# A change to a kernel

A Trainium2 kernel in raw Bass. Each change is traced through the code before it is run; then its result is given, and at the end why.

## The inputs

From the reference program:

~~~python
kernel_name = 'mk_early_fusion_d1_tok_img256_r4_0d6dc0'
~~~

The reference program's inputs, by name, type and shape:

~~~text
x: float32 [2, 64, 128, 64]
txt: float32 [2, 128, 64]
L0_tok_W: float32 [64, 1152]
L0_attn_W_qkv: float32 [64, 192]
L0_attn_b_qkv: float32 [192]
L0_attn_W_out: float32 [64, 64]
L0_attn_b_out: float32 [64]
L0_ffn_ln1_w: float32 [64]
L0_ffn_ln2_w: float32 [64]
L0_ffn_wq: float32 [64, 64]
L0_ffn_wk: float32 [32, 64]
L0_ffn_wv: float32 [32, 64]
L0_ffn_wo: float32 [64, 64]
L0_ffn_router_w: float32 [8, 64]
L0_ffn_w1: float32 [8, 170, 64]
L0_ffn_w2: float32 [8, 64, 170]
L0_ffn_w3: float32 [8, 170, 64]
~~~

## The kernel

This version passes the check below. Parts that the changes do not touch are left out, as marked.

~~~python
from contextlib import ExitStack
import concourse.bass as bass
from concourse import mybir
F32 = mybir.dt.float32
F32R = mybir.dt.float32r
BF16 = mybir.dt.bfloat16
U32 = mybir.dt.uint32
ALU = mybir.AluOpType
ACT = mybir.ActivationFunctionType
AX = mybir.AxisListType
P = 128
B, C, T, V = 2, 64, 128, 64
PATCH, STRIDE = 16, 8
NBLK = T // STRIDE + 1
NPATCH = T // STRIDE
NF = 2 * (PATCH // 2 + 1)
RUN = 4
TOK = V * NPATCH
TXT = 128
L = TOK + TXT
TILES = L // P
GT = 3
GROUPS = TILES // GT
NG = B * GROUPS
NT = B * TILES
GW = GT * P
NH, NKV, HD = 4, 2, 16
NE, HID = 8, 170
NCH = NE * HID
PAIRS = NE // 2
CUT = (0, 114, 226, 340)
CHUNKS = PAIRS * 3
HIDP = 114
WCOLS = 2 * NCH + NE
LN_SCALE = 2.0 ** 40
LN2_20 = 20 * 0.6931471805599453
NEG = -1e30
PRING = 4
def chunk(c):
    return (c // 3) * 2 * HID + CUT[c % 3], CUT[c % 3 + 1] - CUT[c % 3]
def s1_units(tile):
    n = (tile % TILES + 1) * P
    return [(h, k, min(512, n - k), k + 512 >= n) for k in range(0, n, 512) for h in range(NH)]
def s1_chunks(tile):
    return -(-(tile % TILES + 1) * P // 512)
def wave(groups, stages):
    return [(stages[k], groups[s - k]) for s in range(len(groups) + len(stages) - 1)
            for k in reversed(range(len(stages))) if 0 <= s - k < len(groups)]
def merged(main, side):
    order = [((i + 0.5) / len(main), 0, item) for i, item in enumerate(main)]
    order += [((i + 0.5) / len(side), 1, item) for i, item in enumerate(side)]
    return [item for _, _, item in sorted(order, key=lambda x: x[:2])]
def maxima_items(tiles):
    items, waiting = [], []
    for t in tiles:
        units = len(s1_units(t))
        for i in range(units):
            items.append(("max", t, i))
            if i == units // 2 and waiting:
                items.append(("max_row", waiting.pop()))
        waiting.append(t)
    return items + [("max_row", t) for t in waiting]
def attention_items(n, side):
    steps = GT * (n % GROUPS) + GT
    items = []
    for j in range(steps):
        items += [("score", n, j, h) for h in range(NH)]
        if j:
            items.append(("weigh", n, j - 1))
    items += [("weigh", n, steps - 1), ("y_copy", n), ("y_turn", n)]
    return merged(items, side)
def plan():
    g = [list(range(GROUPS * b, GROUPS * b + GROUPS)) for b in range(B)]
    stages_a = ["a_stats", "a_norm", "a_qkv", "a_sums", "a_kv"]
    stages_b = ["b_out", "b_norm", "b_turn", "b_qkv", "b_rope", "b_split", "b_qk"]
    stages_w = ["w_turn", "w_out", "w_norm", "w_split", "w_route"]
    tiles = [list(range(GT * n, GT * n + GT)) for n in range(NG)]
    order = [("tokens", 0)] + wave(g[0], stages_a) + [("kv", 0), ("tokens", 1)] + wave(g[0], stages_b)
    order += maxima_items(tiles[0])
    side = wave(g[1], stages_a) + [("kv", 1)] + wave(g[1], stages_b)
    first = attention_items(0, maxima_items(tiles[1])) + attention_items(1, maxima_items(tiles[2])) + attention_items(2, [])
    order += merged(first, side)
    order += maxima_items(tiles[3])
    order += attention_items(3, maxima_items(tiles[4])) + attention_items(4, maxima_items(tiles[5]))
    order += attention_items(5, wave(g[0], stages_w))
    return order + wave(g[1], stages_w)
def build(nc, x, txt, w_tok, qkv_w, qkv_b, w_vT, out_w, out_b, ln1, ln2, w_ffn, woT, routerT, w1T, w3T, w2T, dft, consts, out):
    with ExitStack() as ctx:
        def sb(name, shape, dt=F32):
            return ctx.enter_context(nc.sbuf_tensor(name, shape, dt))
        def sem(name):
            return ctx.enter_context(nc.semaphore(name))
        X = sb("X", [P, B, NBLK, RUN, V])
# ... lines 94 to 98 left out
        WR = work[:, 0:WCOLS]
        cut = lambda first, k, pat, **kw: work[:, first * GT * C:(first + 2 * k) * GT * C].rearrange(pat, s=2, c=C, **kw)
        SQ = cut(0, 1, "p (s t c) -> p s t c", t=GT)
        QK2 = cut(2, 2, "p (s t a c) -> p s t a c", t=GT, a=2)
        Q4 = cut(6, 1, "p (s t c) -> p s t c", t=GT)
        KK = cut(8, 2, "p (s t a c) -> p s t a c", t=GT, a=2)
        Q2 = cut(12, 1, "p (s t c) -> p s t c", t=GT)
        HN = cut(14, 1, "p (s t c) -> p s t c", t=GT)
        WH = sb("WH", [P, WCOLS], F32R)
        WL = sb("WL", [P, WCOLS], F32R)
        W2 = sb("W2", [HIDP, CHUNKS, P])
        G = sb("G", [P, 2, RUN, 64])
        dft_sb = sb("dft_sb", [NF, PATCH])
        cst = sb("cst", [P, 128 + 2 * TILES * HD + NE])
        ident = cst[:, 0:128]
# ... lines 114 to 118 left out
        bias = sb("bias", [P, 5])
        b_eps5, b_eps6, b_zero, b_20, b_eps11 = (bias[:, i:i + 1] for i in range(5))
# ... lines 121 to 127 left out
        WVO = sb("WVO", [C + 1, C])
        KVS = sb("KVS", [C, B, C])
        KVST = sb("KVST", [C, B, C])
        KVO = sb("KVO", [C, B, C])
        Wffn = sb("Wffn", [C, P])
        WoT = sb("WoT", [C, C])
        st = sb("st", [P, NG, 64])
        kst = sb("kst", [C, B, 4])
        KVA = sb("KVA", [P, B, C + 1])
        BN = sb("BN", [P, NG, GT, 6])
        MV = sb("MV", [P, NG, GT, 2])
        H = sb("H", [P, NT, C])
        D = sb("D", [P, NT, C])
# ... lines 141 to 146 left out
        RT = sb("RT", [P, 2, 2, GT, 6, HD])
        HL = sb("HL", [P, 2, GT, 6, 4, HD], F32R)
        QT = sb("QT", [P, NH, NT * P], F32R)
        KT = sb("KT", [P, NKV, NT * P], F32R)
        VA = sb("VA", [P, NT, NKV, 32])
        MXC = sb("MXC", [P, NT, NH, 3])
        NM = sb("NM", [P, NT, NH])
        ML = sb("ML", [P, NT, NH, 2], F32R)
        Xf = X[:, :, :, :, :].rearrange("p b k r v -> p (b k r v)")
        PR = Xf[:, 0:PRING * NH * GW].rearrange("p (s h q) -> p s h q", s=PRING, h=NH)
        yo = PRING * NH * GW
        YS = Xf[:, yo:yo + 2 * GW].rearrange("p (s q) -> p s q", s=2)
        YN = Xf[:, yo + 2 * GW:yo + 2 * GW + NT * C].rearrange("p (t h e) -> p t h e", h=NH, e=HD)
        FL = sb("FL", [P, 2, GT, 2, C], F32R)
        FT = sb("FT", [P, NG, GW], F32R)
        RL = sb("RL", [P, NT, NE])
        TOP = sb("TOP", [P, NT, NE])
        IDX = sb("IDX", [P, NT, NE], U32)
        IDF = sb("IDF", [P, NT, 2])
        WA = sb("WA", [P, NT, NE])
        WB = sb("WB", [P, NT, NE])
        SI = Xf[0:HIDP, 0:3 * GW].rearrange("p (s q) -> p s q", s=3)
        HH = Xf[0:HIDP, 3 * GW:6 * GW].rearrange("p (s q) -> p s q", s=3)
        YW = Xf[:, 6 * GW:6 * GW + 3 * NE * C].rearrange("p (s e c) -> p s e c", s=3, e=NE)
        bank = [ctx.enter_context(nc.psum_tensor(f"bank{i}", [P, 512], F32)) for i in range(8)]
        names = """s_x0 s_x1 s_wtok s_cst s_wa s_wf s_w2 s_txt s_out
            g_ready g_done c_bf c_bias c_ones w_split w_small w_rows w2_zero wvo_ready wvo_done bout_zero
# ... lines 174 to 182 left out
        order = plan()
        def follow(stages):
            for kind, *args in order:
                if kind in stages:
                    stages[kind](*args)
        def linker(eng, chain):
            count = [0]
            def link(ins):
                count[0] += 1
                ins.then_inc(chain, 1)
                eng.wait_ge(chain, count[0])
            return link
        def bc(ap, shape):
            return ap.unsqueeze(len(ap.shape)).to_broadcast(shape)
        def tiles(n):
            return slice(GT * n, GT * n + GT)
# ... lines 199 to 216 left out
        def _(po):
# ... lines 218 to 238 left out
            link(po.memset(KT[64:P, :, :].bitcast(F32), 0.0))
            po.memset(KT[64:66, :, :].bitcast(F32), 1.0).then_inc(z["w_rows"], 1)
            po.wait_ge(z["w_rows"], 1)
            def a_sums(n):
                r = st[:, n, 21:27].rearrange("p (t two) -> p t two", two=2)
                q, k = QK2[:, n % 2, :, 0, :], QK2[:, n % 2, :, 1, :]
                po.wait_ge(z["a_sqr"], n + 1)
                po.tensor_tensor(Q4[:, n % 2, :, :], q, q, ALU.mult).then_inc(z["a_q4"], 1)
                po.wait_ge(z["a_r"], n + 1)
                if n >= 2:
                    po.wait_ge(z["a_kv"], n - 1)
                link(po.tensor_tensor(KK[:, n % 2, :, 0, :], k, bc(r[:, :, 1], [P, GT, C]), ALU.mult))
                po.tensor_tensor(KK[:, n % 2, :, 1, :], KK[:, n % 2, :, 0, :], KK[:, n % 2, :, 0, :], ALU.mult).then_inc(z["a_kk"], 1)
# ... lines 252 to 281 left out
            def w_norm(n):
                po.wait_ge(z["w_ss"], n + 1)
                po.tensor_tensor(H[:, tiles(n), :], H[:, tiles(n), :], D[:, tiles(n), :], ALU.add).then_inc(z["w_h"], 1)
            follow({"a_sums": a_sums, "b_rope": b_rope, "max": max_split, "score": causal, "w_norm": w_norm})
            for n in range(NG):
                for r in range(GT):
                    t = GT * n + r
# ... lines 289 to 296 left out
        def _(ac):
# ... lines 298 to 329 left out
            def rsqrt_tiny(dst, src, tmp, rows=P):
                link(ac.activation(tmp, src, ACT.Ln, bias=b_zero[0:rows], scale=LN_SCALE))
                return ac.activation(dst, tmp, ACT.Exp, bias=b_20[0:rows], scale=-0.5)
            def tokens(b):
                ac.wait_ge(z["tok_done"], b + 1)
                for half in range(2):
                    rows = slice(C * half, C * half + C)
                    ac.activation(hfm[rows, :].rearrange("p (v k) -> p v k", k=NPATCH),
                                  bank[6][rows, :].rearrange("p (k v) -> p v k", k=NPATCH), ACT.Copy).then_inc(z["h_fm"], 1)
                ac.wait_ge(z["h_tp"], b + 1)
                ac.activation(H[:, TILES * b:TILES * b + 8, :].rearrange("p (h t) c -> p h t c", h=2),
                              bank[7][:, :].rearrange("p (t h c) -> p h t c", t=4, h=2), ACT.Copy).then_inc(z["h_copied"], 1)
# ... lines 342 to 358 left out
            def a_sums(n):
                ac.wait_ge(z["a_n2"], n + 1)
                rsqrt_tiny(st[:, n, 33:36], st[:, n, 27:30], st[:, n, 30:33]).then_inc(z["a_rq"], 1)
# ... lines 362 to 364 left out
            def kv(b):
                ac.wait_ge(z["p_c"], b + 1)
                rsqrt_tiny(kst[:, b, 2:3], kst[:, b, 0:1], kst[:, b, 1:2], C).then_inc(z["p_rc"], 1)
            def b_out(n):
                ac.wait_ge(z["b_var"], n + 1)
                rsqrt(st[:, n, 18:21], MV[:, n, :, 1], st[:, n, 15:18], 1 + 1e-6, b_eps11).then_inc(z["b_rr"], 1)
                rsqrt(st[:, n, 12:15], MV[:, n, :, 1], st[:, n, 9:12], 1.0, b_eps5).then_inc(z["b_rstd"], 1)
# ... lines 372 to 378 left out
                q = bank[7][:, 0:GT * P].rearrange("p (t c) -> p t c", c=P)
                ac.activation(QKs[:, n % 2, :, :, :].rearrange("p t h e -> p t (h e)"), q[:, :, 0:96], ACT.Copy).then_inc(z["b_qkc"], 1)
                ac.activation(VA[:, tiles(n), :, 0:HD], q[:, :, 96:128].rearrange("p t (v e) -> p t v e", e=HD), ACT.Copy).then_inc(z["b_qkc"], 1)
            def b_qk(n):
                for t in range(GT * n, GT * n + GT):
                    ac.wait_ge(z["b_qt"], t + 1)
                    ac.activation(QT[0:64, :, t * P:t * P + P], bank[6][0:64, :].rearrange("p (h q) -> p h q", h=NH), ACT.Copy).then_inc(z["b_qT"], 1)
            units = [0]
            def score(n, j, h):
                q0 = max(0, P * (j - GT * (n % GROUPS)))
# ... lines 389 to 410 left out
            def w_route(n):
                ac.wait_ge(z["w_lg"], n + 1)
                ac.activation(RL[:, tiles(n), :], RL[:, tiles(n), :], ACT.Exp, bias=b_zero).then_inc(z["w_e"], 1)
            follow({"tokens": tokens, "a_stats": a_stats, "a_norm": a_norm, "a_qkv": a_qkv, "a_sums": a_sums, "a_kv": a_kv,
                    "kv": kv, "b_out": b_out, "b_turn": b_turn, "b_qkv": b_qkv, "b_qk": b_qk, "score": score,
                    "y_copy": y_copy, "w_turn": w_turn, "w_out": w_out, "w_split": w_split, "w_route": w_route})
            u = 0
            for n in range(NG):
                for c in range(CHUNKS):
                    m = chunk(c)[1]
                    ac.wait_ge(z["m_a"], u + 1)
                    if u >= 3:
                        ac.wait_ge(z["m_h"], u - 2)
                    ac.activation(SI[0:m, u % 3, :], bank[u % 2][0:m, 0:GW], ACT.Silu, bias=b_zero[0:m]).then_inc(z["m_s"], 1)
                    u += 1
        @block.vector
        def _(ve):
# ... lines 428 to 446 left out
            ve.tensor_tensor(WL[:, :], WR[:, :], WH[:, :], ALU.subtract).then_inc(z["w_split"], 1)
# ... lines 448 to 463 left out
            def a_norm(n):
                ve.wait_ge(z["a_rstd"], n + 1)
                normalised(n, lambda r: D[:, GT * n + r, :], 12, z["a_xn"])
            def a_sums(n):
                r = st[:, n, 21:27]
                ve.wait_ge(z["a_sqr"], n + 1)
                link(ve.tensor_reduce(st[:, n, 15:21], QK2[:, n % 2, :, :, :].rearrange("p t a c -> p (t a) c"), AX.X, ALU.add))
                link(ve.tensor_scalar(r, st[:, n, 15:21], 1e-7, None, ALU.add))
                ve.reciprocal(r, r).then_inc(z["a_r"], 1)
                ve.wait_ge(z["a_r"], n + 1)
                rq = r.rearrange("p (t two) -> p t two", two=2)[:, :, 0]
                ve.wait_ge(z["a_q4"], n + 1)
                link(ve.tensor_reduce(st[:, n, 27:30], Q4[:, n % 2, :, :], AX.X, ALU.add))
                link(ve.tensor_tensor(st[:, n, 27:30], st[:, n, 27:30], rq, ALU.mult))
                link(ve.tensor_tensor(st[:, n, 27:30], st[:, n, 27:30], rq, ALU.mult))
                ve.tensor_scalar(st[:, n, 27:30], st[:, n, 27:30], 1e-24, None, ALU.max).then_inc(z["a_n2"], 1)
            def a_kv(n):
                b, g = divmod(n, GROUPS)
                rq = st[:, n, 21:27].rearrange("p (t two) -> p t two", two=2)[:, :, 0]
                ve.wait_ge(z["a_rq"], n + 1)
                link(ve.tensor_tensor(st[:, n, 36:39], st[:, n, 33:36], rq, ALU.mult))
                if n >= 2:
                    ve.wait_ge(z["a_q2tp"], n - 1)
                for r in range(GT):
                    ins = ve.tensor_scalar(Q2[:, n % 2, r, :], QK2[:, n % 2, r, 0, :], st[:, n, 36 + r:37 + r], None, ALU.mult)
                ins.then_inc(z["a_q2n"], 1)
                ve.wait_ge(z["a_kv"], n + 1)
                if g == 0:
                    ins = ve.tensor_copy(KVA[:, b, :], bank[7][:, 0:C + 1])
                else:
                    ve.wait_ge(z["a_kvs"], n)
                    ins = ve.tensor_tensor(KVA[:, b, :], KVA[:, b, :], bank[7][:, 0:C + 1], ALU.add)
                ins.then_inc(z["a_kvs"], 1)
            def kv(b):
                ve.wait_ge(z["a_kvs"], GROUPS * (b + 1))
                ve.tensor_scalar(kst[:, b, 0:1], KVA[C:P, b, C:C + 1], 1e-24, None, ALU.max).then_inc(z["p_c"], 1)
                ve.wait_ge(z["p_rc"], b + 1)
                ve.tensor_scalar(KVS[:, b, :], KVA[0:C, b, 0:C], kst[:, b, 2:3], L ** -0.5, ALU.mult, ALU.mult).then_inc(z["p_kvs"], 1)
                ve.wait_ge(z["p_tp"], b + 1)
                ve.tensor_copy(KVST[:, b, :], bank[6][0:C, 0:C]).then_inc(z["p_kvT"], 1)
                ve.wait_ge(z["p_kvo"], b + 1)
                ve.tensor_copy(KVO[:, b, :], bank[7][0:C, 0:C]).then_inc(z["p_kvoS"], 1)
            def b_out(n):
                ve.wait_ge(z["b_o"], n + 1)
                ve.tensor_tensor(H[:, tiles(n), :], H[:, tiles(n), :], bank[7][:, 0:GT * C].rearrange("p (t c) -> p t c", c=C), ALU.add).then_inc(z["b_h1"], 1)
                ve.wait_ge(z["b_h1"], n + 1)
                stats(n, z["b_var"])
# ... lines 511 to 525 left out
                    ve.tensor_copy(HL[:, s, :, 0:NH, 2 + slot, :], HL[:, s, :, 0:NH, 1 - slot, :])
                ve.tensor_copy(HL[:, s, :, NH:6, 2:4, :].rearrange("p t h a e -> p t h (a e)"),
                               HL[:, s, :, NH:6, 0:2, :].rearrange("p t h a e -> p t h (a e)")).then_inc(z["b_hl"], 1)
            def b_qk(n):
                for t in range(GT * n, GT * n + GT):
                    ve.wait_ge(z["b_qt"], t + 1)
                    ve.tensor_copy(KT[0:64, :, t * P:t * P + P], bank[7][0:64, 0:NKV * P].rearrange("p (h q) -> p h q", h=NKV)).then_inc(z["b_kT"], 1)
            unit = [0]
            def row_max(t, i):
                h, k, w, _ = s1_units(t)[i]
                u = unit[0]
                unit[0] += 1
                ve.wait_ge(z["s_done"], u + 1)
                ve.tensor_reduce(MXC[:, t, h, k // 512:k // 512 + 1], bank[u % 2][:, 0:w], AX.X, ALU.max, negate=True).then_inc(z["s_max"], 1)
                if i == len(s1_units(t)) - 1:
                    ve.wait_ge(z["s_max"], unit[0])
                    ve.tensor_reduce(NM[:, t, :], MXC[:, t, :, 0:s1_chunks(t)], AX.X, ALU.min).then_inc(z["s_nm"], 1)
# ... lines 543 to 569 left out
            def w_route(n):
                t3 = tiles(n)
                ve.wait_ge(z["w_r"], n + 1)
                lg = bank[7][:, 0:GT * NE].rearrange("p (t e) -> p t e", e=NE)
                link(ve.tensor_reduce(st[:, n, 52:55], lg, AX.X, ALU.max, negate=True))
                ve.tensor_tensor(RL[:, t3, :], lg, bc(st[:, n, 52:55], [P, GT, NE]), ALU.add).then_inc(z["w_lg"], 1)
                ve.wait_ge(z["w_e"], n + 1)
                ve.tensor_reduce(st[:, n, 55:58], RL[:, t3, :], AX.X, ALU.add)
                for t in range(GT * n, GT * n + GT):
                    ins = ve.max(TOP[:, t, :], RL[:, t, :])
# ... lines 580 to 591 left out
                link(ins)
                link(ve.tensor_tensor(WA[:, t3, :], WA[:, t3, :], WB[:, t3, :], ALU.add))
                ve.tensor_tensor(WA[:, t3, :], WA[:, t3, :], bc(st[:, n, 58:61], [P, GT, NE]), ALU.mult).then_inc(z["w_wt"], 1)
            follow({"a_stats": a_stats, "a_norm": a_norm, "a_sums": a_sums, "a_kv": a_kv, "kv": kv, "b_out": b_out, "b_norm": b_norm,
                    "b_split": b_split, "b_qk": b_qk, "max": row_max, "max_row": max_row, "y_turn": y_turn,
                    "w_out": w_out, "w_norm": w_norm, "w_route": w_route})
            ve.wait_ge(z["w_wt"], NG)
            u = 0
            for n in range(NG):
                for c in range(CHUNKS):
                    m = chunk(c)[1]
                    ve.wait_ge(z["m_s"], u + 1)
                    ve.wait_ge(z["m_b"], u + 1)
                    if u >= 3:
                        ve.wait_ge(z["m_y"], u - 2)
                    ve.tensor_tensor(HH[0:m, u % 3, :], SI[0:m, u % 3, :], bank[2 + u % 2][0:m, 0:GW], ALU.mult).then_inc(z["m_h"], 1)
                    u += 1
                for r in range(GT):
                    t = GT * n + r
                    ve.wait_ge(z["m_y"], CHUNKS * (n + 1))
                    if t >= 3:
                        ve.wait_ge(z["m_tr"], t - 2)
                    ve.tensor_tensor(YW[:, t % 3], bank[4 + r][:, :].rearrange("p (e c) -> p e c", c=C), bc(WA[:, t, :], [P, NE, C]), ALU.mult).then_inc(z["m_yw"], 1)
        @block.tensor
        def _(pe):
            pe.wait_ge(z["s_wtok"], 32)
# ... lines 618 to 628 left out
            def take(i, read, count):
                if i in reader:
                    pe.wait_ge(*reader[i])
                reader[i] = (z[read], count)
                return bank[i]
            def tokens(b):
                pe.wait_ge((z["s_x0"], z["s_x1"])[b], 16 * (2 + 2 * RUN))
                dst = take(6, "h_fm", 2 * b + 2)
                taps = [(j, q) for j in range(2) for q in range(RUN)]
                for i, (j, q) in enumerate(taps):
                    for half in range(2):
                        xs = X[:, b, j:j + NPATCH, q, V // 2 * half:V // 2 * half + V // 2]
                        ins = pe.matmul(dst[C * half:C * half + C, :], G[:, j, q, :], xs, start=(i == 0), stop=(i == 2 * RUN - 1),
                                        tile_position=(0, C * half))
                ins.then_inc(z["tok_done"], 1)
                pe.wait_ge(z["h_fm"], 2 * b + 2)
                dst = take(7, "h_copied", b + 1)
                for t in range(4):
                    ins = pe.transpose(dst[:, P * t:P * t + P], hfm[:, P * t:P * t + P], ident)
                ins.then_inc(z["h_tp"], 1)
# ... lines 649 to 674 left out
                ins.then_inc(z["a_kv"], 1)
                pe.wait_ge(z["a_q2n"], n + 1)
                turn(take(6, "a_q2T", n + 1), lambda r: Q2[:, n % 2, r, :], "a_q2tp")
            def kv(b):
                pe.wait_ge(z["p_kvs"], b + 1)
                pe.transpose(take(6, "p_kvT", b + 1)[0:C, 0:C], KVS[:, b, :], ident[0:C, 0:C]).then_inc(z["p_tp"], 1)
                pe.wait_ge(z["p_kvT"], b + 1)
                pe.matmul(take(7, "p_kvoS", b + 1)[0:C, 0:C], KVST[:, b, :], Wout[:, :], start=True, stop=True).then_inc(z["p_kvo"], 1)
            def b_out(n):
                pe.wait_ge(z["p_kvoS"], n // GROUPS + 1)
                pe.wait_ge(z["a_q2T"], n + 1)
                dst = take(7, "b_h1", n + 1)
                for r in range(GT):
                    o = dst[:, C * r:C * r + C]
                    pe.matmul(o, xnT[:, n, P * r:P * r + P], WVO[:, :], start=True, stop=False)
                    ins = pe.matmul(o, q2T[:, n, P * r:P * r + P], KVO[:, n // GROUPS, :], start=False, stop=True)
                ins.then_inc(z["b_o"], 1)
# ... lines 692 to 697 left out
                for r in range(GT):
                    ins = pe.matmul(dst[:, P * r:P * r + P], hnT[:, n % 2, P * r:P * r + P], Wffn[:, :], start=True, stop=True)
                ins.then_inc(z["b_q"], 1)
            def b_qk(n):
                pe.wait_ge(z["b_hl"], n + 1)
                for t in range(GT * n, GT * n + GT):
                    src = HL[:, n % 2, t % GT].bitcast(F32).rearrange("p h a e -> p h (a e)")
                    dst = take(6, "b_qT", t + 1)
                    for h in range(NH):
                        pe.transpose(dst[0:64, P * h:P * h + P], src[:, h], ident)
                    dst = take(7, "b_kT", t + 1)
                    for h in range(NKV):
                        ins = pe.transpose(dst[0:64, P * h:P * h + P], src[:, NH + h], ident)
                    ins.then_inc(z["b_qt"], 1)
            unit = [0]
            def row_max(t, i):
                b = t // TILES
                h, k, w, diag = s1_units(t)[i]
                u = unit[0]
                unit[0] += 1
                if u == 0:
                    pe.wait_ge(z["c_bf"], 2)
                    pe.wait_ge(z["w_rows"], 1)
                if i == 0:
                    pe.wait_ge(z["b_qT"], t + 1)
                    pe.wait_ge(z["b_kT"], t + 1)
                if u >= 2:
                    pe.wait_ge(z["s_max"], u - 1)
                o = bank[u % 2]
                k0 = b * L + k
                ins = pe.matmul(o[:, 0:w], QT[:, h, t * P:t * P + P], KT[:, h // 2, k0:k0 + w], start=True, stop=not diag)
                if diag:
                    ins = pe.matmul(o[:, w - P:w], identb[:, :], maskb[:, :], start=False, stop=True)
                ins.then_inc(z["s_done"], 1)
# ... lines 732 to 795 left out
                    for w, first in ((WH, True), (WL, False)):
                        ins = pe.matmul(dst[:, NE * r:NE * r + NE], FT[:, n, P * r:P * r + P], w[:, 2 * NCH:WCOLS], start=first, stop=not first)
                ins.then_inc(z["w_r"], 1)
            follow({"tokens": tokens, "a_norm": a_norm, "a_qkv": a_qkv, "a_kv": a_kv, "kv": kv, "b_out": b_out, "b_turn": b_turn,
                    "b_qkv": b_qkv, "b_qk": b_qk, "max": row_max, "max_row": max_row, "score": score, "weigh": weigh, "y_turn": y_turn,
                    "w_turn": w_turn, "w_out": w_out, "w_split": w_split, "w_route": w_route})
            pe.wait_ge(z["s_w2"], 64)
            pe.wait_ge(z["w_lg"], NG)
            def hidden(n, c, u):
                c0, m = chunk(c)
                for k, (base, dst, sem_) in enumerate(((0, bank[u % 2], z["m_a"]), (NCH, bank[2 + u % 2], z["m_b"]))):
                    if u >= 2:
                        pe.wait_ge((z["m_s"], z["m_h"])[k], u - 1)
                    for w, first in ((WH, True), (WL, False)):
                        ins = pe.matmul(dst[0:m, 0:GW], w[:, base + c0:base + c0 + m], FT[:, n, :], start=first, stop=not first)
                    ins.then_inc(sem_, 1)
            def combine(n, c, u):
                m = chunk(c)[1]
                pair, k = divmod(c, 3)
                lo, hi = ((0, C), (0, P), (C, P))[k]
                pe.wait_ge(z["m_h"], u + 1)
                if c == 0 and n:
                    pe.wait_ge(z["m_yw"], GT * n)
                for r in range(GT):
                    ins = pe.matmul(bank[4 + r][:, P * pair + lo:P * pair + hi], HH[0:m, u % 3, P * r:P * r + P], W2[0:m, c, lo:hi],
                                    start=(c == 0), stop=(c == CHUNKS - 1), skip_group_check=True)
                ins.then_inc(z["m_y"], 1)
            todo = [(n, c, CHUNKS * n + c) for n in range(NG) for c in range(CHUNKS)]
            for i, item in enumerate(todo):
                hidden(*item)
                if i:
                    combine(*todo[i - 1])
            combine(*todo[-1])
def kernel(x, txt, L0_tok_W, L0_attn_W_qkv, L0_attn_b_qkv, L0_attn_W_out, L0_attn_b_out, L0_ffn_ln1_w, L0_ffn_ln2_w,
           L0_ffn_wq, L0_ffn_wk, L0_ffn_wv, L0_ffn_wo, L0_ffn_router_w, L0_ffn_w1, L0_ffn_w2, L0_ffn_w3):
    import numpy as np
# ... lines 832 to 839 left out
    consts = np.concatenate([np.eye(P), table(np.cos(angle), np.cos(angle)), table(-np.sin(angle), np.sin(angle)),
                             np.tile(np.arange(NE), (P, 1))], axis=1)
# ... lines 842 to 855 left out
    args = {n: nc.dram_tensor(f"in_{n}", a.shape, F32, kind="ExternalInput").ap() for n, a in arrays.items()}
    out = nc.dram_tensor("out_h", [B, L, C], F32, kind="ExternalOutput").ap()
# ... lines 858 to 861 left out
~~~

## The check

Each version is built for the chip and then run in the instruction-level simulator with its race detector on. The run must end, and the outputs must be finite and agree with the reference within bounds. A version can fail by a data race, a semaphore race, a deadlock, NaN or inf, wrong values, a read of memory that it has not written, or a refusal by the build. The simulator fills memory that was never written with NaN and refuses most reads of bytes that still belong to an earlier tile. The race detector takes semaphore waits and drains, with what follows from them, as order. Queue order serves between TensorE's matmuls and transposes, except in the row-tile case below; on another engine it does not order a compute instruction's write after an earlier compute instruction's read, whatever the distance. It also counts as data races, when nothing orders them, two engines on one PSUM bank and 32-partition quadrant, reads included; two matmuls from different row tiles of one tiling mode into one bank and quadrant; and two Pool instructions in which different Q7 cores both read or both write the same 16 partitions, the cores being counted from each operand's start partition. A wait on an engine's compute instruction covers its earlier compute instructions. Most reads of SBUF or PSUM bytes last written under another tensor's name are refused, padding included.

## Change 1, to the kernel above

~~~diff
--- before.py
+++ after.py
@@ -36,6 +36,9 @@
 LN2_20 = 20 * 0.6931471805599453
 NEG = -1e30
 PRING = 4
+HRING = 4
+MLAG = 2
+SKEW = 3
 def chunk(c):
     return (c // 3) * 2 * HID + CUT[c % 3], CUT[c % 3 + 1] - CUT[c % 3]
 def s1_units(tile):
@@ -43,10 +46,14 @@
     return [(h, k, min(512, n - k), k + 512 >= n) for k in range(0, n, 512) for h in range(NH)]
 def s1_chunks(tile):
     return -(-(tile % TILES + 1) * P // 512)
-def wave(groups, stages):
-    return [(stages[k], groups[s - k]) for s in range(len(groups) + len(stages) - 1)
-            for k in reversed(range(len(stages))) if 0 <= s - k < len(groups)]
+def wave(groups, stages, skew):
+    items = []
+    for s in range(len(stages) + skew * (len(groups) - 1)):
+        items += [(stages[s - skew * i], n) for i, n in enumerate(groups) if 0 <= s - skew * i < len(stages)]
+    return items
 def merged(main, side):
+    if not side:
+        return list(main)
     order = [((i + 0.5) / len(main), 0, item) for i, item in enumerate(main)]
     order += [((i + 0.5) / len(side), 1, item) for i, item in enumerate(side)]
     return [item for _, _, item in sorted(order, key=lambda x: x[:2])]
@@ -66,24 +73,61 @@
     for j in range(steps):
         items += [("score", n, j, h) for h in range(NH)]
         if j:
-            items.append(("weigh", n, j - 1))
+            items.insert(len(items) - 2, ("weigh", n, j - 1))
     items += [("weigh", n, steps - 1), ("y_copy", n), ("y_turn", n)]
     return merged(items, side)
+STAGES_TOKENS = [f"tap{i}" for i in range(2 * RUN)] + ["tok_copy", "tok_turn", "tok_place"]
+STAGES_A = ["a_stats", "a_rstd", "a_norm", "a_turn", "a_xT", "a_qkv", "a_square", "a_r", "a_s4", "a_rq", "a_q2", "a_kv", "a_end"]
+STAGES_KV = ["kv_sum", "kv_rsqrt", "kv_scale", "kv_turn", "kv_T", "kv_out", "kv_end"]
+STAGES_B = ["b_mix", "b_h1", "b_rr", "b_norm", "b_turn", "b_hT", "b_proj", "b_copy", "b_rope", "b_split"] + [
+    f"b_{what}{r}" for r in range(GT) for what in ("qk", "put")]
+STAGES_W = ["w_turn", "w_yT", "w_out", "w_x2", "w_rs", "w_norm", "w_ft", "w_fT", "w_route", "w_top", "w_exp", "w_weights"]
+TAKES = {"tok_turn": {7: "tok_place"}, "a_turn": {6: "a_xT"}, "a_qkv": {6: "a_square", 7: "a_square"}, "a_kv": {6: "a_end", 7: "a_end"},
+         "kv_turn": {6: "kv_T"}, "kv_out": {7: "kv_end"}, "b_mix": {7: "b_h1"}, "b_turn": {6: "b_hT"}, "b_proj": {7: "b_copy"},
+         "b_qk0": {6: "b_put0", 7: "b_put0"}, "b_qk1": {6: "b_put1", 7: "b_put1"}, "b_qk2": {6: "b_put2", 7: "b_put2"},
+         "w_turn": {6: "w_yT"}, "w_out": {7: "w_x2"}, "w_ft": {6: "w_fT"}, "w_route": {7: "w_top"},
+         "max_row": {6: None}, "y_turn": {7: None}}
+FREED_BY = {"a_square": "a_kv", "b_norm": "b_turn", "b_turn": "b_proj", "b_copy": "b_rope", "b_rope": "b_split", "b_split": "b_qk2",
+            "w_turn": "w_out", "w_norm": "w_ft"}
+def settled(items):
+    chains = (STAGES_TOKENS, STAGES_A, STAGES_KV, STAGES_B, STAGES_W)
+    chain_of = {k: chain for chain in chains for k in chain}
+    done, holder, out = set(), {}, []
+    def emit(item):
+        if item in done:
+            return
+        kind, n = item[:2]
+        chain = chain_of.get(kind, (kind,))
+        i = chain.index(kind)
+        if i:
+            emit((chain[i - 1], n))
+        if kind in FREED_BY and n >= 2:
+            emit((FREED_BY[kind], n - 2))
+        for bank in TAKES.get(kind, {}):
+            if bank in holder:
+                emit(holder[bank])
+        for bank, reader in TAKES.get(kind, {}).items():
+            holder.pop(bank, None)
+            if reader:
+                holder[bank] = (reader, n)
+        done.add(item)
+        out.append(item)
+    for item in items:
+        emit(item)
+    return out
 def plan():
     g = [list(range(GROUPS * b, GROUPS * b + GROUPS)) for b in range(B)]
-    stages_a = ["a_stats", "a_norm", "a_qkv", "a_sums", "a_kv"]
-    stages_b = ["b_out", "b_norm", "b_turn", "b_qkv", "b_rope", "b_split", "b_qk"]
-    stages_w = ["w_turn", "w_out", "w_norm", "w_split", "w_route"]
     tiles = [list(range(GT * n, GT * n + GT)) for n in range(NG)]
-    order = [("tokens", 0)] + wave(g[0], stages_a) + [("kv", 0), ("tokens", 1)] + wave(g[0], stages_b)
+    def batch(b, side_a=()):
+        return merged(wave(g[b], STAGES_A, SKEW), side_a) + [(k, b) for k in STAGES_KV] + wave(g[b], STAGES_B, SKEW)
+    order = [(k, 0) for k in STAGES_TOKENS] + batch(0, [(k, 1) for k in STAGES_TOKENS])
     order += maxima_items(tiles[0])
-    side = wave(g[1], stages_a) + [("kv", 1)] + wave(g[1], stages_b)
     first = attention_items(0, maxima_items(tiles[1])) + attention_items(1, maxima_items(tiles[2])) + attention_items(2, [])
-    order += merged(first, side)
+    order += merged(first, batch(1))
     order += maxima_items(tiles[3])
     order += attention_items(3, maxima_items(tiles[4])) + attention_items(4, maxima_items(tiles[5]))
-    order += attention_items(5, wave(g[0], stages_w))
-    return order + wave(g[1], stages_w)
+    order += attention_items(5, wave(g[0], STAGES_W, SKEW))
+    return settled(order + wave(g[1], STAGES_W, SKEW))
 def build(nc, x, txt, w_tok, qkv_w, qkv_b, w_vT, out_w, out_b, ln1, ln2, w_ffn, woT, routerT, w1T, w3T, w2T, dft, consts, out):
     with ExitStack() as ctx:
         def sb(name, shape, dt=F32):
@@ -165,9 +209,9 @@
         IDF = sb("IDF", [P, NT, 2])
         WA = sb("WA", [P, NT, NE])
         WB = sb("WB", [P, NT, NE])
-        SI = Xf[0:HIDP, 0:3 * GW].rearrange("p (s q) -> p s q", s=3)
-        HH = Xf[0:HIDP, 3 * GW:6 * GW].rearrange("p (s q) -> p s q", s=3)
-        YW = Xf[:, 6 * GW:6 * GW + 3 * NE * C].rearrange("p (s e c) -> p s e c", s=3, e=NE)
+        SI = Xf[0:HIDP, 0:HRING * GW].rearrange("p (s q) -> p s q", s=HRING)
+        HH = Xf[0:HIDP, HRING * GW:2 * HRING * GW].rearrange("p (s q) -> p s q", s=HRING)
+        YW = Xf[:, 2 * HRING * GW:2 * HRING * GW + 3 * NE * C].rearrange("p (s e c) -> p s e c", s=3, e=NE)
         bank = [ctx.enter_context(nc.psum_tensor(f"bank{i}", [P, 512], F32)) for i in range(8)]
         names = """s_x0 s_x1 s_wtok s_cst s_wa s_wf s_w2 s_txt s_out
             g_ready g_done c_bf c_bias c_ones w_split w_small w_rows w2_zero wvo_ready wvo_done bout_zero
@@ -239,11 +283,15 @@
             link(po.memset(KT[64:P, :, :].bitcast(F32), 0.0))
             po.memset(KT[64:66, :, :].bitcast(F32), 1.0).then_inc(z["w_rows"], 1)
             po.wait_ge(z["w_rows"], 1)
-            def a_sums(n):
+            def a_q4(n):
+                q = QK2[:, n % 2, :, 0, :]
+                po.wait_ge(z["a_sqr"], n + 1)
+                if n >= 2:
+                    po.wait_ge(z["a_n2"], n - 1)
+                po.tensor_tensor(Q4[:, n % 2, :, :], q, q, ALU.mult).then_inc(z["a_q4"], 1)
+            def a_k(n):
                 r = st[:, n, 21:27].rearrange("p (t two) -> p t two", two=2)
-                q, k = QK2[:, n % 2, :, 0, :], QK2[:, n % 2, :, 1, :]
-                po.wait_ge(z["a_sqr"], n + 1)
-                po.tensor_tensor(Q4[:, n % 2, :, :], q, q, ALU.mult).then_inc(z["a_q4"], 1)
+                k = QK2[:, n % 2, :, 1, :]
                 po.wait_ge(z["a_r"], n + 1)
                 if n >= 2:
                     po.wait_ge(z["a_kv"], n - 1)
@@ -282,7 +330,7 @@
             def w_norm(n):
                 po.wait_ge(z["w_ss"], n + 1)
                 po.tensor_tensor(H[:, tiles(n), :], H[:, tiles(n), :], D[:, tiles(n), :], ALU.add).then_inc(z["w_h"], 1)
-            follow({"a_sums": a_sums, "b_rope": b_rope, "max": max_split, "score": causal, "w_norm": w_norm})
+            follow({"a_r": a_q4, "a_s4": a_k, "b_rope": b_rope, "max": max_split, "score": causal, "w_rs": w_norm})
             for n in range(NG):
                 for r in range(GT):
                     t = GT * n + r
@@ -330,12 +378,13 @@
             def rsqrt_tiny(dst, src, tmp, rows=P):
                 link(ac.activation(tmp, src, ACT.Ln, bias=b_zero[0:rows], scale=LN_SCALE))
                 return ac.activation(dst, tmp, ACT.Exp, bias=b_20[0:rows], scale=-0.5)
-            def tokens(b):
+            def tok_copy(b):
                 ac.wait_ge(z["tok_done"], b + 1)
                 for half in range(2):
                     rows = slice(C * half, C * half + C)
                     ac.activation(hfm[rows, :].rearrange("p (v k) -> p v k", k=NPATCH),
-                                  bank[6][rows, :].rearrange("p (k v) -> p v k", k=NPATCH), ACT.Copy).then_inc(z["h_fm"], 1)
+                                  bank[2][rows, :].rearrange("p (k v) -> p v k", k=NPATCH), ACT.Copy).then_inc(z["h_fm"], 1)
+            def tok_place(b):
                 ac.wait_ge(z["h_tp"], b + 1)
                 ac.activation(H[:, TILES * b:TILES * b + 8, :].rearrange("p (h t) c -> p h t c", h=2),
                               bank[7][:, :].rearrange("p (t h c) -> p h t c", t=4, h=2), ACT.Copy).then_inc(z["h_copied"], 1)
@@ -379,10 +428,9 @@
                 q = bank[7][:, 0:GT * P].rearrange("p (t c) -> p t c", c=P)
                 ac.activation(QKs[:, n % 2, :, :, :].rearrange("p t h e -> p t (h e)"), q[:, :, 0:96], ACT.Copy).then_inc(z["b_qkc"], 1)
                 ac.activation(VA[:, tiles(n), :, 0:HD], q[:, :, 96:128].rearrange("p t (v e) -> p t v e", e=HD), ACT.Copy).then_inc(z["b_qkc"], 1)
-            def b_qk(n):
-                for t in range(GT * n, GT * n + GT):
-                    ac.wait_ge(z["b_qt"], t + 1)
-                    ac.activation(QT[0:64, :, t * P:t * P + P], bank[6][0:64, :].rearrange("p (h q) -> p h q", h=NH), ACT.Copy).then_inc(z["b_qT"], 1)
+            def b_put(t):
+                ac.wait_ge(z["b_qt"], t + 1)
+                ac.activation(QT[0:64, :, t * P:t * P + P], bank[6][0:64, :].rearrange("p (h q) -> p h q", h=NH), ACT.Copy).then_inc(z["b_qT"], 1)
             units = [0]
             def score(n, j, h):
                 q0 = max(0, P * (j - GT * (n % GROUPS)))
@@ -411,17 +459,18 @@
             def w_route(n):
                 ac.wait_ge(z["w_lg"], n + 1)
                 ac.activation(RL[:, tiles(n), :], RL[:, tiles(n), :], ACT.Exp, bias=b_zero).then_inc(z["w_e"], 1)
-            follow({"tokens": tokens, "a_stats": a_stats, "a_norm": a_norm, "a_qkv": a_qkv, "a_sums": a_sums, "a_kv": a_kv,
-                    "kv": kv, "b_out": b_out, "b_turn": b_turn, "b_qkv": b_qkv, "b_qk": b_qk, "score": score,
-                    "y_copy": y_copy, "w_turn": w_turn, "w_out": w_out, "w_split": w_split, "w_route": w_route})
+            follow({"tok_copy": tok_copy, "tok_place": tok_place, "a_rstd": a_stats, "a_xT": a_norm, "a_square": a_qkv, "a_rq": a_sums,
+                    "a_end": a_kv, "kv_rsqrt": kv, "b_rr": b_out, "b_hT": b_turn, "b_copy": b_qkv,
+                    "b_put0": lambda n: b_put(GT * n), "b_put1": lambda n: b_put(GT * n + 1), "b_put2": lambda n: b_put(GT * n + 2),
+                    "score": score, "y_copy": y_copy, "w_yT": w_turn, "w_rs": w_out, "w_fT": w_split, "w_exp": w_route})
             u = 0
             for n in range(NG):
                 for c in range(CHUNKS):
                     m = chunk(c)[1]
                     ac.wait_ge(z["m_a"], u + 1)
-                    if u >= 3:
-                        ac.wait_ge(z["m_h"], u - 2)
-                    ac.activation(SI[0:m, u % 3, :], bank[u % 2][0:m, 0:GW], ACT.Silu, bias=b_zero[0:m]).then_inc(z["m_s"], 1)
+                    if u >= HRING:
+                        ac.wait_ge(z["m_h"], u - HRING + 1)
+                    ac.activation(SI[0:m, u % HRING, :], bank[u % 2][0:m, 0:GW], ACT.Silu, bias=b_zero[0:m]).then_inc(z["m_s"], 1)
                     u += 1
         @block.vector
         def _(ve):
@@ -464,12 +513,14 @@
             def a_norm(n):
                 ve.wait_ge(z["a_rstd"], n + 1)
                 normalised(n, lambda r: D[:, GT * n + r, :], 12, z["a_xn"])
-            def a_sums(n):
+            def a_r(n):
                 r = st[:, n, 21:27]
                 ve.wait_ge(z["a_sqr"], n + 1)
                 link(ve.tensor_reduce(st[:, n, 15:21], QK2[:, n % 2, :, :, :].rearrange("p t a c -> p (t a) c"), AX.X, ALU.add))
                 link(ve.tensor_scalar(r, st[:, n, 15:21], 1e-7, None, ALU.add))
                 ve.reciprocal(r, r).then_inc(z["a_r"], 1)
+            def a_s4(n):
+                r = st[:, n, 21:27]
                 ve.wait_ge(z["a_r"], n + 1)
                 rq = r.rearrange("p (t two) -> p t two", two=2)[:, :, 0]
                 ve.wait_ge(z["a_q4"], n + 1)
@@ -477,8 +528,7 @@
                 link(ve.tensor_tensor(st[:, n, 27:30], st[:, n, 27:30], rq, ALU.mult))
                 link(ve.tensor_tensor(st[:, n, 27:30], st[:, n, 27:30], rq, ALU.mult))
                 ve.tensor_scalar(st[:, n, 27:30], st[:, n, 27:30], 1e-24, None, ALU.max).then_inc(z["a_n2"], 1)
-            def a_kv(n):
-                b, g = divmod(n, GROUPS)
+            def a_q2(n):
                 rq = st[:, n, 21:27].rearrange("p (t two) -> p t two", two=2)[:, :, 0]
                 ve.wait_ge(z["a_rq"], n + 1)
                 link(ve.tensor_tensor(st[:, n, 36:39], st[:, n, 33:36], rq, ALU.mult))
@@ -487,6 +537,8 @@
                 for r in range(GT):
                     ins = ve.tensor_scalar(Q2[:, n % 2, r, :], QK2[:, n % 2, r, 0, :], st[:, n, 36 + r:37 + r], None, ALU.mult)
                 ins.then_inc(z["a_q2n"], 1)
+            def a_end(n):
+                b, g = divmod(n, GROUPS)
                 ve.wait_ge(z["a_kv"], n + 1)
                 if g == 0:
                     ins = ve.tensor_copy(KVA[:, b, :], bank[7][:, 0:C + 1])
@@ -494,13 +546,16 @@
                     ve.wait_ge(z["a_kvs"], n)
                     ins = ve.tensor_tensor(KVA[:, b, :], KVA[:, b, :], bank[7][:, 0:C + 1], ALU.add)
                 ins.then_inc(z["a_kvs"], 1)
-            def kv(b):
+            def kv_sum(b):
                 ve.wait_ge(z["a_kvs"], GROUPS * (b + 1))
                 ve.tensor_scalar(kst[:, b, 0:1], KVA[C:P, b, C:C + 1], 1e-24, None, ALU.max).then_inc(z["p_c"], 1)
+            def kv_scale(b):
                 ve.wait_ge(z["p_rc"], b + 1)
                 ve.tensor_scalar(KVS[:, b, :], KVA[0:C, b, 0:C], kst[:, b, 2:3], L ** -0.5, ALU.mult, ALU.mult).then_inc(z["p_kvs"], 1)
+            def kv_T(b):
                 ve.wait_ge(z["p_tp"], b + 1)
                 ve.tensor_copy(KVST[:, b, :], bank[6][0:C, 0:C]).then_inc(z["p_kvT"], 1)
+            def kv_end(b):
                 ve.wait_ge(z["p_kvo"], b + 1)
                 ve.tensor_copy(KVO[:, b, :], bank[7][0:C, 0:C]).then_inc(z["p_kvoS"], 1)
             def b_out(n):
@@ -526,10 +581,9 @@
                     ve.tensor_copy(HL[:, s, :, 0:NH, 2 + slot, :], HL[:, s, :, 0:NH, 1 - slot, :])
                 ve.tensor_copy(HL[:, s, :, NH:6, 2:4, :].rearrange("p t h a e -> p t h (a e)"),
                                HL[:, s, :, NH:6, 0:2, :].rearrange("p t h a e -> p t h (a e)")).then_inc(z["b_hl"], 1)
-            def b_qk(n):
-                for t in range(GT * n, GT * n + GT):
-                    ve.wait_ge(z["b_qt"], t + 1)
-                    ve.tensor_copy(KT[0:64, :, t * P:t * P + P], bank[7][0:64, 0:NKV * P].rearrange("p (h q) -> p h q", h=NKV)).then_inc(z["b_kT"], 1)
+            def b_put(t):
+                ve.wait_ge(z["b_qt"], t + 1)
+                ve.tensor_copy(KT[0:64, :, t * P:t * P + P], bank[7][0:64, 0:NKV * P].rearrange("p (h q) -> p h q", h=NKV)).then_inc(z["b_kT"], 1)
             unit = [0]
             def row_max(t, i):
                 h, k, w, _ = s1_units(t)[i]
@@ -573,6 +627,8 @@
                 lg = bank[7][:, 0:GT * NE].rearrange("p (t e) -> p t e", e=NE)
                 link(ve.tensor_reduce(st[:, n, 52:55], lg, AX.X, ALU.max, negate=True))
                 ve.tensor_tensor(RL[:, t3, :], lg, bc(st[:, n, 52:55], [P, GT, NE]), ALU.add).then_inc(z["w_lg"], 1)
+            def w_weights(n):
+                t3 = tiles(n)
                 ve.wait_ge(z["w_e"], n + 1)
                 ve.tensor_reduce(st[:, n, 55:58], RL[:, t3, :], AX.X, ALU.add)
                 for t in range(GT * n, GT * n + GT):
@@ -592,26 +648,31 @@
                 link(ins)
                 link(ve.tensor_tensor(WA[:, t3, :], WA[:, t3, :], WB[:, t3, :], ALU.add))
                 ve.tensor_tensor(WA[:, t3, :], WA[:, t3, :], bc(st[:, n, 58:61], [P, GT, NE]), ALU.mult).then_inc(z["w_wt"], 1)
-            follow({"a_stats": a_stats, "a_norm": a_norm, "a_sums": a_sums, "a_kv": a_kv, "kv": kv, "b_out": b_out, "b_norm": b_norm,
-                    "b_split": b_split, "b_qk": b_qk, "max": row_max, "max_row": max_row, "y_turn": y_turn,
-                    "w_out": w_out, "w_norm": w_norm, "w_route": w_route})
+            follow({"a_stats": a_stats, "a_norm": a_norm, "a_r": a_r, "a_s4": a_s4, "a_q2": a_q2, "a_end": a_end,
+                    "kv_sum": kv_sum, "kv_scale": kv_scale, "kv_T": kv_T, "kv_end": kv_end,
+                    "b_h1": b_out, "b_norm": b_norm, "b_split": b_split,
+                    "b_put0": lambda n: b_put(GT * n), "b_put1": lambda n: b_put(GT * n + 1), "b_put2": lambda n: b_put(GT * n + 2),
+                    "max": row_max, "max_row": max_row, "y_turn": y_turn,
+                    "w_x2": w_out, "w_norm": w_norm, "w_top": w_route, "w_weights": w_weights})
             ve.wait_ge(z["w_wt"], NG)
-            u = 0
-            for n in range(NG):
-                for c in range(CHUNKS):
-                    m = chunk(c)[1]
-                    ve.wait_ge(z["m_s"], u + 1)
-                    ve.wait_ge(z["m_b"], u + 1)
-                    if u >= 3:
-                        ve.wait_ge(z["m_y"], u - 2)
-                    ve.tensor_tensor(HH[0:m, u % 3, :], SI[0:m, u % 3, :], bank[2 + u % 2][0:m, 0:GW], ALU.mult).then_inc(z["m_h"], 1)
-                    u += 1
-                for r in range(GT):
-                    t = GT * n + r
-                    ve.wait_ge(z["m_y"], CHUNKS * (n + 1))
-                    if t >= 3:
-                        ve.wait_ge(z["m_tr"], t - 2)
-                    ve.tensor_tensor(YW[:, t % 3], bank[4 + r][:, :].rearrange("p (e c) -> p e c", c=C), bc(WA[:, t, :], [P, NE, C]), ALU.mult).then_inc(z["m_yw"], 1)
+            def weighted(t):
+                ve.wait_ge(z["m_y"], CHUNKS * (t // GT + 1))
+                if t >= 3:
+                    ve.wait_ge(z["m_tr"], t - 2)
+                ve.tensor_tensor(YW[:, t % 3], bank[4 + t % 4][:, :].rearrange("p (e c) -> p e c", c=C), bc(WA[:, t, :], [P, NE, C]),
+                                 ALU.mult).then_inc(z["m_yw"], 1)
+            for u in range(NG * CHUNKS):
+                n, c = divmod(u, CHUNKS)
+                m = chunk(c)[1]
+                ve.wait_ge(z["m_s"], u + 1)
+                ve.wait_ge(z["m_b"], u + 1)
+                if u >= HRING:
+                    ve.wait_ge(z["m_y"], u - HRING + 1)
+                ve.tensor_tensor(HH[0:m, u % HRING, :], SI[0:m, u % HRING, :], bank[2 + u % 2][0:m, 0:GW], ALU.mult).then_inc(z["m_h"], 1)
+                if n and MLAG <= c + 1 < MLAG + GT:
+                    weighted(GT * (n - 1) + c + 1 - MLAG)
+            for r in range(GT):
+                weighted(GT * (NG - 1) + r)
         @block.tensor
         def _(pe):
             pe.wait_ge(z["s_wtok"], 32)
@@ -631,16 +692,18 @@
                     pe.wait_ge(*reader[i])
                 reader[i] = (z[read], count)
                 return bank[i]
-            def tokens(b):
-                pe.wait_ge((z["s_x0"], z["s_x1"])[b], 16 * (2 + 2 * RUN))
-                dst = take(6, "h_fm", 2 * b + 2)
-                taps = [(j, q) for j in range(2) for q in range(RUN)]
-                for i, (j, q) in enumerate(taps):
-                    for half in range(2):
-                        xs = X[:, b, j:j + NPATCH, q, V // 2 * half:V // 2 * half + V // 2]
-                        ins = pe.matmul(dst[C * half:C * half + C, :], G[:, j, q, :], xs, start=(i == 0), stop=(i == 2 * RUN - 1),
-                                        tile_position=(0, C * half))
-                ins.then_inc(z["tok_done"], 1)
+            def tap(b, i):
+                if i == 0:
+                    pe.wait_ge((z["s_x0"], z["s_x1"])[b], 16 * (2 + 2 * RUN))
+                    take(2, "h_fm", 2 * b + 2)
+                j, q = divmod(i, RUN)
+                for half in range(2):
+                    xs = X[:, b, j:j + NPATCH, q, V // 2 * half:V // 2 * half + V // 2]
+                    ins = pe.matmul(bank[2][C * half:C * half + C, :], G[:, j, q, :], xs, start=(i == 0), stop=(i == 2 * RUN - 1),
+                                    tile_position=(0, C * half))
+                if i == 2 * RUN - 1:
+                    ins.then_inc(z["tok_done"], 1)
+            def tok_turn(b):
                 pe.wait_ge(z["h_fm"], 2 * b + 2)
                 dst = take(7, "h_copied", b + 1)
                 for t in range(4):
@@ -675,9 +738,10 @@
                 ins.then_inc(z["a_kv"], 1)
                 pe.wait_ge(z["a_q2n"], n + 1)
                 turn(take(6, "a_q2T", n + 1), lambda r: Q2[:, n % 2, r, :], "a_q2tp")
-            def kv(b):
+            def kv_turn(b):
                 pe.wait_ge(z["p_kvs"], b + 1)
                 pe.transpose(take(6, "p_kvT", b + 1)[0:C, 0:C], KVS[:, b, :], ident[0:C, 0:C]).then_inc(z["p_tp"], 1)
+            def kv_out(b):
                 pe.wait_ge(z["p_kvT"], b + 1)
                 pe.matmul(take(7, "p_kvoS", b + 1)[0:C, 0:C], KVST[:, b, :], Wout[:, :], start=True, stop=True).then_inc(z["p_kvo"], 1)
             def b_out(n):
@@ -698,17 +762,16 @@
                 for r in range(GT):
                     ins = pe.matmul(dst[:, P * r:P * r + P], hnT[:, n % 2, P * r:P * r + P], Wffn[:, :], start=True, stop=True)
                 ins.then_inc(z["b_q"], 1)
-            def b_qk(n):
-                pe.wait_ge(z["b_hl"], n + 1)
-                for t in range(GT * n, GT * n + GT):
-                    src = HL[:, n % 2, t % GT].bitcast(F32).rearrange("p h a e -> p h (a e)")
-                    dst = take(6, "b_qT", t + 1)
-                    for h in range(NH):
-                        pe.transpose(dst[0:64, P * h:P * h + P], src[:, h], ident)
-                    dst = take(7, "b_kT", t + 1)
-                    for h in range(NKV):
-                        ins = pe.transpose(dst[0:64, P * h:P * h + P], src[:, NH + h], ident)
-                    ins.then_inc(z["b_qt"], 1)
+            def b_qk(t):
+                pe.wait_ge(z["b_hl"], t // GT + 1)
+                src = HL[:, t // GT % 2, t % GT].bitcast(F32).rearrange("p h a e -> p h (a e)")
+                dst = take(6, "b_qT", t + 1)
+                for h in range(NH):
+                    pe.transpose(dst[0:64, P * h:P * h + P], src[:, h], ident)
+                dst = take(7, "b_kT", t + 1)
+                for h in range(NKV):
+                    ins = pe.transpose(dst[0:64, P * h:P * h + P], src[:, NH + h], ident)
+                ins.then_inc(z["b_qt"], 1)
             unit = [0]
             def row_max(t, i):
                 b = t // TILES
@@ -796,9 +859,15 @@
                     for w, first in ((WH, True), (WL, False)):
                         ins = pe.matmul(dst[:, NE * r:NE * r + NE], FT[:, n, P * r:P * r + P], w[:, 2 * NCH:WCOLS], start=first, stop=not first)
                 ins.then_inc(z["w_r"], 1)
-            follow({"tokens": tokens, "a_norm": a_norm, "a_qkv": a_qkv, "a_kv": a_kv, "kv": kv, "b_out": b_out, "b_turn": b_turn,
-                    "b_qkv": b_qkv, "b_qk": b_qk, "max": row_max, "max_row": max_row, "score": score, "weigh": weigh, "y_turn": y_turn,
-                    "w_turn": w_turn, "w_out": w_out, "w_split": w_split, "w_route": w_route})
+            def tap_of(i):
+                return lambda b: tap(b, i)
+            stages = {f"tap{i}": tap_of(i) for i in range(2 * RUN)}
+            stages.update({"tok_turn": tok_turn, "a_turn": a_norm, "a_qkv": a_qkv, "a_kv": a_kv, "kv_turn": kv_turn, "kv_out": kv_out,
+                           "b_mix": b_out, "b_turn": b_turn, "b_proj": b_qkv,
+                           "b_qk0": lambda n: b_qk(GT * n), "b_qk1": lambda n: b_qk(GT * n + 1), "b_qk2": lambda n: b_qk(GT * n + 2),
+                           "max": row_max, "max_row": max_row, "score": score, "weigh": weigh, "y_turn": y_turn,
+                           "w_turn": w_turn, "w_out": w_out, "w_ft": w_split, "w_route": w_route})
+            follow(stages)
             pe.wait_ge(z["s_w2"], 64)
             pe.wait_ge(z["w_lg"], NG)
             def hidden(n, c, u):
@@ -814,18 +883,20 @@
                 pair, k = divmod(c, 3)
                 lo, hi = ((0, C), (0, P), (C, P))[k]
                 pe.wait_ge(z["m_h"], u + 1)
-                if c == 0 and n:
-                    pe.wait_ge(z["m_yw"], GT * n)
-                for r in range(GT):
-                    ins = pe.matmul(bank[4 + r][:, P * pair + lo:P * pair + hi], HH[0:m, u % 3, P * r:P * r + P], W2[0:m, c, lo:hi],
+                for r in range(GT):
+                    t = GT * n + r
+                    if c == 0 and t >= 4:
+                        pe.wait_ge(z["m_yw"], t - 3)
+                    ins = pe.matmul(bank[4 + t % 4][:, P * pair + lo:P * pair + hi], HH[0:m, u % HRING, P * r:P * r + P], W2[0:m, c, lo:hi],
                                     start=(c == 0), stop=(c == CHUNKS - 1), skip_group_check=True)
                 ins.then_inc(z["m_y"], 1)
             todo = [(n, c, CHUNKS * n + c) for n in range(NG) for c in range(CHUNKS)]
             for i, item in enumerate(todo):
                 hidden(*item)
-                if i:
-                    combine(*todo[i - 1])
-            combine(*todo[-1])
+                if i >= MLAG:
+                    combine(*todo[i - MLAG])
+            for item in todo[-MLAG:]:
+                combine(*item)
 def kernel(x, txt, L0_tok_W, L0_attn_W_qkv, L0_attn_b_qkv, L0_attn_W_out, L0_attn_b_out, L0_ffn_ln1_w, L0_ffn_ln2_w,
            L0_ffn_wq, L0_ffn_wk, L0_ffn_wv, L0_ffn_wo, L0_ffn_router_w, L0_ffn_w1, L0_ffn_w2, L0_ffn_w3):
     import numpy as np
~~~

### Trace

1. Hunks in order.
 - `HRING = 4`, `MLAG = 2`, `SKEW = 3` are new constants.
 - `wave` takes a skew and `merged` accepts an empty side.
 - `weigh` moves between the second and third score of a step.
 - Stage lists, `TAKES`, `FREED_BY` and `settled` reorder the plan that all engines follow.
 - `SI`, `HH` and `YW` move inside `Xf`.
 - Pool `a_sums` splits into `a_q4` and `a_k`, with a new wait on `a_n2`.
 - Token taps move from bank 6 to bank 2 and become eight items.
 - ACT, DVE and PE functions split or get new keys; `b_qk` becomes one item per tile.
 - The expert tail uses four `SI`/`HH` slots, banks `4 + t % 4`, a lag of two, and a deferred `weighted`.

2. Sizes. TILES = 9, GROUPS = 3, NG = 6, NT = 18, GW = 384. Xf holds 2·17·4·64 = 8704 elements per partition. `SI` is 0..1536, `HH` 1536..3072, `YW` 3072..4608. Are the three disjoint, and are the old bytes free? `PR` covers 0..6144, so all three lie under it. PE read `PR` in `weigh`. ACT's first `SI` write waits `m_a`, which PE raises after all of `follow`. DVE's first `HH` write waits `m_s` and `m_b`, so PE's older reads are covered. `YN` starts at 6912 and is not touched. Closed.

3. Does `wave` with SKEW 3 keep dependencies? Stage k of group i is at step k+3i, lower groups first. `a_square` (6) of group i+2 falls at 12+3i; `a_kv` (11) of group i at 11+3i. So `FREED_BY` is already met and `settled` does not recurse between `a_square(n)` and `a_kv(n-2)`. `b_split` (9) of i+2 is at 15+3i, `b_qk2` (14) of i at 14+3i. `b_rope` of i+2 is at 14+3i, `b_split` of i at 9+3i. `b_turn` of i+2 at 10+3i follows `b_proj` of i at 6+3i. Batch 1's groups find n-2 finished or in the same wave.

4. Can PE block on a bank whose reader stands later in that reader's stream? `a_qkv(i+2)` and `a_kv(i)` share step 11+3i; the `a_kv` item comes first, and before `a_qkv` the line `emit(holder[bank])` brings out `a_end(i)`. Each reader in `TAKES` is the stage next after its taker, so nothing unfinished lies between them. `b_qk1(i)` and `b_proj(i+2)` meet at 12+3i; `b_put1(i)` is pulled ahead. `max_row` and `y_turn` take and read within one item, hence `None`. PE's `a_kv` waits `a_q2n`, raised by `a_q2`, an earlier stage. Since all engines follow one order, waits point backwards. No cycle is seen.

5. `QK2` reuse: PE raises `a_kv` before it waits `a_q2n`, so does `a_kv` alone leave DVE's `a_q2` read open? ACT's `a_end(n-2)` precedes ACT's `a_square(n)` (both at 12+3i, lower group first). Its body is left out; the printed `take(6, "a_q2T", n + 1)` shows that it reads the turned Q2, after `a_q2tp`, which follows `a_q2n`. The old wave had the same order. The wait lines in ACT `a_qkv` are left out.

6. Pool. `a_q4(n)` overwrites `Q4` slot n%2 and now waits `a_n2` ≥ n-1, raised after DVE reduced slot n-2. `a_r` of i+2 is at 13+3i and `a_s4` of i at 8+3i, so no deadlock. `a_k` keeps its waits on `a_r` and `a_kv`. DVE `a_s4` waits `a_q4` of the preceding item. `a_kk` still follows `a_q4` on Pool, so PE's wait covers both Pool reads of `QK2`.

7. Split DVE functions: are locals still defined? `a_s4` redefines `r`, `a_q2` defines `rq`, `a_end` defines b and g, `w_weights` defines t3. Read after write on the same engine: `a_s4` waits `a_r`, and `a_q2` comes after that wait. `kv_scale` reads `KVA` after `a_kvs` was awaited. The left-out middle of `w_weights` is not judged.

8. Bank 2 for taps. For b=1, tap 0 executes `take(2, "h_fm", 4)`, which waits `h_fm` ≥ 2, the reads of b=0. Other items may now run between taps, but no printed item before attention uses bank 2, so the accumulation stays open safely: the two halves lie in different quadrants, and the Trainium skill's PSUM page says that a start clears only its bank and quadrants. `tok_turn(1)` waits `h_fm` ≥ 4, so later scores on PE come after ACT's reads. ACT's rewrite of `hfm` for b=1 waits `tok_done` = 2, after PE's transposes of b=0. The PE preamble's banks are left out; the taps read `G`.

9. `weigh` earlier: `len(items) - 2` puts `weigh(j-1)` after two scores of j. All four scores of j-1 precede it in every stream, so PE waits for exponentials that need no later PE work. Score's ring lines are left out.

10. Tail rings. `HH` slot u%4: DVE waits `m_y` ≥ u-3, so combine u-4 is done; for u=4 that is 1. ACT waits `m_h` ≥ u-3 before reusing `SI`. PE issues hidden(i), then combine(i-2). hidden(u) waits `m_s` and `m_h` ≥ u-1; DVE's u-2 needs combine u-6, issued before. No circle.

11. Deferred `weighted`, n=1. After u=13 (c=1) comes weighted(0), after 14 weighted(1), after 15 weighted(2). weighted(0) needs `m_y` ≥ 12: combine(11) follows hidden(13), needing only `m_h` = 12. combine(12) then needs t=3 no wait (bank 7), t=4 `m_yw` ≥ 1, t=5 `m_yw` ≥ 2. It follows hidden(14), so DVE can do u=14 and weighted(1) first. weighted(2) follows u=15, whose hidden(15) follows combine(12), and combine(12) does not need weighted(2). Generally combine(12n) needs `m_yw` ≥ 3n-1, given after u=12n+2. The last three run after the loop, with `m_y` = 72 from the final two combines.

12. PSUM overlap: while weighted(2) reads bank 6, combine(13) writes banks 7, 4, 5. At t=6, bank 6 waits `m_yw` ≥ 3, exactly weighted(2). Is bank 7 free at t=3? PE waits `w_lg` ≥ NG, raised by DVE's last read of bank 7. The one start at c=0 clears each bank, as the columns not yet written are then overwritten. `YW` slot t%3 keeps its `m_tr` wait; Pool's consumer lines are left out.

13. Weighing: no fault appears. The riskiest new access is combine's write into bank `4 + t % 4` beside DVE's deferred read, closed by `pe.wait_ge(z["m_yw"], t - 3)`. What remains is left-out bodies whose order may have leaned on the former plan. The forecast is a pass.

Verdict before the run: it passes the check (chance of passing: 82 in 100).

### Result

The version deadlocked.

~~~text
DeadlockException: Deadlock detected!
simulate(): machine quiescent with 41 timeline(s) still parked — deadlock:
  core 0 I-1556: parked on SemWait { wait: SyncWait { sync_type: semaphore, id: 164, ant_name: Some("b_qt"), wait_mode: sem_ge_imm, wait_value: Some(4), wait_reg: None }, receive_overhead_ns: 7 }
  core 0 I-159: parked on SemWait { wait: SyncWait { sync_type: semaphore, id: 169, ant_name: Some("s_nm"), wait_mode: sem_ge_imm, wait_value: Some(1), wait_reg: None }, receive_overhead_ns: 35 }
[cut]
~~~

## Trying a fix

One parked wait needs `b_qt` at 4, the other `s_nm` at 1; the list is cut after these two. `b_put` waits `z["b_qt"], t + 1`, so 4 belongs to tile 3, and it is right only if PE turns tiles 0, 1, 2, 3 in that order. In `STAGES_B`, `b_qk0` is stage 10 and `b_qk2` stage 14. With `SKEW = 3`, `b_qk0` of group 1 falls at step 13, ahead of `b_qk2` of group 0 at 14. Tile 3's turn raises `b_qt` only to 3. PE's turn of tile 2 then calls `take(6, "b_qT", t + 1)` and waits `b_qT` at 4, which needs ACT's `b_put(3)`, and that waits `b_qt` at 4. The `s_nm` wait is likely only downstream. The call `wave(g[b], STAGES_B, SKEW)` with the split `b_qk` stages set this off. With the waits left as they are, a repair must keep tiles ascending for every counter, `row_max`'s waits included, so the plan is the place. No other printed chain feeds one counter from several stages of a group.

~~~diff
--- before.py
+++ after.py
@@ -120,5 +120,5 @@
     tiles = [list(range(GT * n, GT * n + GT)) for n in range(NG)]
     def batch(b, side_a=()):
-        return merged(wave(g[b], STAGES_A, SKEW), side_a) + [(k, b) for k in STAGES_KV] + wave(g[b], STAGES_B, SKEW)
+        return merged(wave(g[b], STAGES_A, SKEW), side_a) + [(k, b) for k in STAGES_KV] + wave(g[b], STAGES_B, SKEW + 1)
     order = [(k, 0) for k in STAGES_TOKENS] + batch(0, [(k, 1) for k in STAGES_TOKENS])
     order += maxima_items(tiles[0])
~~~

With a skew of 4, `b_qk0` of the next group shares step 14 with `b_qk2`, and the lower group comes first. `settled` pulls `b_put2` before `b_qk0` takes the banks, so turns and puts both run by tile number. Slot reuse two groups back gains distance, and `b_proj` still pulls the open put. No space or count changes. The remaining risk is a second fault in left-out bodies that the early deadlock hid, attention and the tail above all. Chance of passing: 77 in 100.

The patched version passed the check.

The run confirms that tiles now reach `b_qt` in rising order and that left-out code hid no further fault in this check; it was not run on a chip. The patch cures the fault by starting neighbouring groups of `STAGES_B` four stages apart instead of three. "No other printed chain feeds one counter from several stages" is too wide: `link` does in `a_r` and `a_s4`, harmlessly. That the `s_nm` wait is downstream was a guess.

## Why change 1 failed

The rule comes from the code: a wait for `t + 1` on a counter that each tile raises by one names tile t only while tiles are turned in rising order. Before the change, one `b_qk(n)` item looped over all three tiles, and groups followed in order, which protected these lines. The cycle is in the program's own waits, so a chip would hang too (not run).

The trace in hindsight. Step 4 went wrong: "Since all engines follow one order, waits point backwards." A common order was taken to match every counter's numbering, without checking that tile numbers rise along it. `ac.wait_ge(z["b_qt"], t + 1)` assumes that they do.

Step 3 compared group i only with i+2, the pairs of `FREED_BY`, never with i+1, where the split `b_qk` stages cross. Step 4's finding that each reader is the stage after its taker is true, but "so nothing unfinished lies between them" does not follow: `emit(holder[bank])` placed `b_put0` of group 1, whose wait needs tile 2's turn, ahead of `b_qk2` of group 0.

Step 4's "No cycle is seen" and step 13's "no fault appears" fall with it. The printed stage lists, `SKEW`, `wave` and `settled` were enough to show this. The tail arithmetic of steps 10 to 12 recounts correctly, and the patched version leaves it as it was.

To carry over. When one loop over tiles is split into several stages of a skewed schedule and its semaphore still counts tiles in numeric order, list the tile numbers in emitted order across adjacent groups and check that they rise by one.
